# A change to a kernel

A Trainium2 kernel in raw Bass. Each change is traced through the code before it is run; then its result is given, and at the end why.

## The inputs

From the reference program:

~~~python
kernel_name = 'mk_flamingo_gated_d4_seqx_r8_9f570c'
~~~

The reference program's inputs, by name, type and shape:

~~~text
x: float32 [4, 512, 128]
ctx_1024: float32 [4, 154, 128]
mask_BxS2_bf1: bool [4, 154]
g_xattn: float32 [4]
g_ffn: float32 [4]
L0_xattn_Wq: float32 [128, 128]
L0_xattn_Wk: float32 [128, 128]
L0_xattn_Wv: float32 [128, 128]
L0_xattn_Wo: float32 [128, 128]
L0_xattn_q_norm_w: float32 [8]
L0_xattn_k_norm_w: float32 [8]
L0_ffn_gate_w: float32 [128, 8]
L0_ffn_gate_b: float32 [8]
L0_ffn_w1: float32 [8, 128, 512]
L0_ffn_b1: float32 [8, 512]
L0_ffn_w2: float32 [8, 512, 128]
L0_ffn_b2: float32 [8, 128]
L1_xattn_Wq: float32 [128, 1024]
L1_xattn_bq: float32 [1024]
L1_xattn_Wk: float32 [128, 1024]
L1_xattn_bk: float32 [1024]
L1_xattn_Wv: float32 [128, 1024]
L1_xattn_bv: float32 [1024]
L1_xattn_Wo: float32 [1024, 128]
L1_xattn_bo: float32 [128]
L1_xattn_ln_gamma: float32 [128]
L1_xattn_ln_beta: float32 [128]
L1_ffn_gate_w: float32 [128, 8]
L1_ffn_gate_up_w: float32 [8, 128, 512]
L1_ffn_down_w: float32 [8, 256, 128]
L2_xattn_Wq: float32 [128, 128]
L2_xattn_bq: float32 [128]
L2_xattn_Wk: float32 [128, 128]
L2_xattn_bk: float32 [128]
L2_xattn_Wv: float32 [128, 128]
L2_xattn_bv: float32 [128]
L2_xattn_Wo: float32 [128, 128]
L2_xattn_bo: float32 [128]
L2_ffn_w_ln1: float32 [128]
L2_ffn_Wq: float32 [128, 1024]
L2_ffn_Wkva: float32 [128, 48]
L2_ffn_Wkvb: float32 [16, 512]
L2_ffn_Wo: float32 [1024, 128]
L2_ffn_w_ln2: float32 [128]
L2_ffn_Wgate: float32 [128, 8]
L2_ffn_expert_bias: float32 [8]
L2_ffn_Wg: float32 [8, 128, 64]
L2_ffn_Wu: float32 [8, 128, 64]
L2_ffn_Wd: float32 [8, 64, 128]
L2_ffn_sWg: float32 [1, 128, 64]
L2_ffn_sWu: float32 [1, 128, 64]
L2_ffn_sWd: float32 [1, 64, 128]
L3_xattn_wq: float32 [8, 8]
L3_xattn_bq: float32 [8]
L3_xattn_wk: float32 [8, 8]
L3_xattn_bk: float32 [8]
L3_xattn_wv: float32 [8, 8]
L3_xattn_bv: float32 [8]
L3_xattn_wo: float32 [128, 128]
L3_xattn_bo: float32 [128]
L3_ffn_gate_w: float32 [16, 128]
L3_ffn_w_gate_up: float32 [16, 128, 128]
L3_ffn_w_down: float32 [16, 64, 128]
L3_ffn_shared_w_gate: float32 [352, 128]
L3_ffn_shared_w_up: float32 [352, 128]
L3_ffn_shared_w_down: float32 [128, 352]
L3_ffn_shared_gate_w: float32 [1, 128]
~~~

## The kernel

This version passes the check below. Parts that the changes do not touch are left out, as marked.

~~~python
from contextlib import ExitStack
import concourse.bass as bass
from concourse import mybir
import numpy as np
F32 = mybir.dt.float32
BF16 = mybir.dt.bfloat16
U8 = mybir.dt.uint8
ALU = mybir.AluOpType
ACT = mybir.ActivationFunctionType
X_AXIS = mybir.AxisListType.X
P = 128
D = 128
B = 4
SEQ = 512
QT = SEQ // P
NT = B * QT
CTX = 154
KC = CTX // 2
H = 16
# ... lines 20 to 23 left out
class Core:
# ... lines 25 to 27 left out
        self.stat = self.sb("stat", [P, NT, 2])
# ... lines 29 to 48 left out
        self.x1 = self.sb("x1", [P, NT, D])
        self.psum = ctx.enter_context(nc.psum_tensor("psum", [P, 8, 512], F32))
    def sb(self, name, shape, dt=F32):
        return self.ctx.enter_context(self.nc.sbuf_tensor(name, shape, dt))
    def sem(self, name):
        return self.ctx.enter_context(self.nc.semaphore(name))
def setup(core, io, loads, first):
    nc = core.nc
    with ExitStack() as scope:
        ctx_rows = scope.enter_context(nc.sbuf_tensor("ctx_rows", [KC, 2 * B, D], F32))
        parts = scope.enter_context(nc.sbuf_tensor("setup_parts", [P, NT, 6], F32))
# ... lines 60 to 155 left out
    def step(self, ins):
        self.n += 1
        ins.then_inc(self.sem, 1)
        return self.n
    def done(self, n=None):
        self.eng.wait_ge(self.sem, at(self.trip, self.per, self.n if n is None else n))
    def close(self):
        assert self.n == self.per, f"{self.n} steps a trip, not {self.per}"
def rows_rstd(core, name, dve_sem, act_sem, rms=False):
# ... lines 165 to 180 left out
def wide_attention(core, L, w, gate, loaded, n_loads, late_loads, slots_out, slots_gate, grouped):
    nc, psum = core.nc, core.psum
    DK, G = 64, 2
# ... lines 184 to 188 left out
    scale = float(DK) ** -0.5
# ... lines 190 to 193 left out
    with ExitStack() as scope:
        def sb(name, shape, dt=F32):
            return scope.enter_context(nc.sbuf_tensor(f"{L}_{name}", shape, dt))
# ... lines 197 to 212 left out
        parts = sb("parts", [P, QT, 6])
        mv = sb("mv", [P, QT, 2])
# ... lines 215 to 223 left out
        with nc.Block() as block:
# ... lines 225 to 275 left out
                    nc.tensor.matmul(psum[:, bank, :], w["wq"][:, g * P:(g + 1) * P], xnT[:], start=True, stop=True).then_inc(s["q_ps"], 1)
# ... lines 277 to 511 left out
            def _(dve):
                v = Steps(dve, s["vec"], 0, 0)
                def summed(b):
                    dve.wait_ge(back[b], 16 * 2 * QT)
                    pairs = results[b].rearrange("p (k d) -> p k d", d=D)
# ... lines 517 to 524 left out
                def normed(b):
                    dve.wait_ge(s["rsd"], b + 1)
                    v.step(nc.vector.reciprocal(core.rstd[:, b * QT:(b + 1) * QT], core.std[:, b * QT:(b + 1) * QT]))
                    v.done()
                    if b >= 3:
                        dve.wait_ge(s["yr"], b - 2)
                    for t in range(QT):
                        n = b * QT + t
                        ins = nc.vector.tensor_scalar(xn[:, b % 3, t, :], core.resid[:, n, :], core.stat[:, n, 0:1], core.rstd[:, n:n + 1],
                                                      ALU.subtract, ALU.mult)
                    ins.then_inc(s["xn"], 1)
# ... lines 536 to 565 left out
                def finished(b, part):
                    if part == 0:
                        dve.wait_ge(s["op"], NG * (b + 1))
                        nc.vector.tensor_tensor(y[:], psum[:, OUT, :].rearrange("p (t d) -> p t d", d=D), xn[:, b % 3], ALU.add).then_inc(s["yr"], 1)
                        dve.wait_ge(s["yr"], b + 1)
                        for t in range(QT):
                            v.step(nc.vector.bn_stats(parts[:, t, :], y[:, t, :]))
                        v.done()
                        for t in range(QT):
                            v.step(nc.vector.bn_aggr(mv[:, t, :], parts[:, t, :]))
                        v.done()
                        nc.vector.tensor_scalar(sdv[:], mv[:, :, 1], LN_EPS, None, ALU.add).then_inc(s["yvar"], 1)
                    if part == 1:
                        dve.wait_ge(s["ysd"], b + 1)
                        v.step(nc.vector.reciprocal(sdv[:], sdv[:]))
                        v.done()
                        for t in range(QT):
                            v.step(nc.vector.tensor_scalar(y[:, t, :], y[:, t, :], mv[:, t, 0:1], sdv[:, t:t + 1], ALU.subtract, ALU.mult))
                        v.done()
                        v.step(nc.vector.tensor_tensor(y[:], y[:], w["gamma"][:].unsqueeze(1).to_broadcast([P, QT, D]), ALU.mult))
                        v.done()
                        v.step(nc.vector.tensor_tensor(y[:], y[:], w["beta"][:].unsqueeze(1).to_broadcast([P, QT, D]), ALU.add))
                        v.done()
                    if part == 2:
                        add_rows(core, v, b, y[:].rearrange("p t d -> p (t d)"), gate, y)
                        keep_rows(core, v, b, y, parts, mv)
# ... lines 592 to 647 left out
def add_rows(core, v, b, src, gate, new, base=None):
    rb = core.resid[:, bass.ds(b * QT, QT), :].rearrange("p t d -> p (t d)") if base is None else base
    v.step(core.nc.vector.scalar_tensor_tensor(out=new[:].rearrange("p t d -> p (t d)"), in0=src,
                                               scalar=1.0 if gate is None else core.gate[:, gate:gate + 1],
                                               in1=rb, op0=ALU.mult, op1=ALU.add))
    v.done()
def keep_rows(core, v, b, new, parts, mv, dest=None):
    nc = core.nc
    rb = (dest or core.resid)[:, bass.ds(b * QT, QT), :].rearrange("p t d -> p (t d)")
    for t in range(QT):
        v.step(nc.vector.bn_stats(parts[:, t, :], new[:, t, :]))
    v.done()
    v.step(nc.vector.tensor_scalar(rb, new[:].rearrange("p t d -> p (t d)"), 1.0, None, ALU.mult))
    for t in range(QT):
        v.step(nc.vector.bn_aggr(mv[:, t, :], parts[:, t, :]))
    v.done()
    v.step(nc.vector.tensor_scalar(core.stat[:, bass.ds(b * QT, QT), :], mv[:], 1.0, None, ALU.mult))
    v.done()
# ... lines 666 to 670 left out
KH = KP // 2
PART = 32
PAD_PENALTY = -1e30
def narrow_attention(core, L, w, gate, kind, loaded, n_loads, late_loads=(), router=None, dispatch=None, pending=None):
    nc, psum = core.nc, core.psum
    rope, masked, plain = kind == "rope", kind == "mask", kind == "plain"
    DK, NG, QB = 8, 4, 3
    MAIN, SLOTS = 128, 5
    UNITS, WIDE = 12, 136
    TAILS = CTX - MAIN
    LANES, OUT, SUMS = 2, 6, 7
    scale = 128.0 ** -0.5 if plain else float(DK) ** -0.5
# ... lines 683 to 693 left out
    with ExitStack() as scope:
        def sb(name, shape, dt=F32):
            return scope.enter_context(nc.sbuf_tensor(f"{L}_{name}", shape, dt))
# ... lines 697 to 710 left out
        parts = sb("parts", [P, QT, 6])
        mv = sb("mv", [P, QT, 2])
        new = oT[:].rearrange("p (t d) -> p t d", d=D)
# ... lines 714 to 718 left out
        if rope:
# ... lines 720 to 729 left out
            wq = core.x1[:, 13, :]
        else:
            wqp = sb("wqp", [P, NG, DK, NG])
            wq = wqp[:].rearrange("p j d c -> p (j d c)")
# ... lines 734 to 749 left out
        if dispatch:
            first_rows = xn[:].rearrange("p f t d -> p (f t) d")
            turned = [rb[:].rearrange("p a b -> p (a b)"), qf[:].rearrange("p t h d -> p (t h d)")]
            tmp = work_tiles(ra[:].rearrange("p a b -> p (a b)"), 2 * QT, dispatch.E)
# ... lines 754 to 760 left out
        def rotated(on, v, x, rows, root, cs, sn, done):
            n = x.shape[1]
            shape, half = [rows, n, NG, DK * NG], DK * NG // 2
# ... lines 764 to 780 left out
        with nc.Block() as block:
# ... lines 782 to 833 left out
            def _(pool):
# ... lines 835 to 841 left out
                    nc.gpsimd.tensor_copy(wqp[:], w["wq"][:].rearrange("p (c j d) -> p j d c", c=NG, j=NG)).then_inc(s["prep"], 1)
                nc.gpsimd.memset(kc[:, :, CTX:KP], 0.0).then_inc(s["k_zero"], 1)
                nc.gpsimd.memset(k4[:], 0.0).then_inc(s["k_zero"], 1)
                if rope:
                    for k, n in enumerate(("kn", "qn")):
                        rows, part = (KH, P)[k], DK // 2
                        cos, sin, cs, sn, wn = (w["kcos"], w["ksin"], kc_t, ks_t, w["kn"]) if k == 0 else (w["qcos"], w["qsin"], qc_t, qs_t, w["qn"])
# ... lines 849 to 891 left out
            def _(pe):
# ... lines 893 to 931 left out
                def first_scores(m):
# ... lines 933 to 945 left out
                    _, half, _, off, count, _ = unit(2 * m)
# ... lines 947 to 955 left out
                def scores(f, i0, i1):
                    if f >= B:
                        return
                    for i in range(i0, i1):
                        n = UNITS * f + i
                        _, half, h, off, count, bank = unit(n)
# ... lines 962 to 1155 left out
            def _(act):
# ... lines 1157 to 1218 left out
                nc.scalar.activation(vz[:].rearrange("p f e -> p (f e)"), core.oneb[:, 0:1].to_broadcast([P, B * NG * WIDE]), ACT.Copy,
                                     scale=0.0).then_inc(s["vz_zero"], 1)
# ... lines 1221 to 1296 left out
            def _(dve):
# ... lines 1298 to 1307 left out
                def normed(f):
                    if f >= B:
                        return
                    if pending and f >= 2:
                        own = slice(f * QT, (f + 1) * QT)
                        dve.wait_ge(late["late_sd"], f - 1)
                        v.step(nc.vector.reciprocal(core.rstd[:, own], core.std[:, own]))
                        v.done()
                    if f >= 2:
                        dve.wait_ge(s["xt_ps"], f - 1)
                    for t in range(QT):
                        n = f * QT + t
                        ins = nc.vector.tensor_scalar(xns[f][:, t, :], core.resid[:, n, :], core.stat[:, n, 0:1], core.rstd[:, n:n + 1],
                                                      ALU.subtract, ALU.mult)
                    ins.then_inc(s["xn"], 1)
# ... lines 1323 to 1345 left out
                def squares(x, rows, root):
                    n = x.shape[1]
                    tmp = ra[0:rows].rearrange("p h d -> p (h d)")[:, 0:n * D]
# ... lines 1349 to 1374 left out
                def maxima(f, i0, i1):
                    if f >= B:
                        return
                    for i in range(i0, i1):
                        n = UNITS * f + i
                        _, half, h, off, count, bank = unit(n)
# ... lines 1381 to 1396 left out
                        nc.vector.tensor_tensor(oT[:, cols], ov[:, cols], rsum[:, cols], ALU.mult).then_inc(s["on"], 1)
# ... lines 1398 to 1495 left out
class Router:
    def __init__(self, core, scope, L, w, E, loaded, n_loads, extra=None, x1=None):
        self.core, self.nc, self.w, self.E = core, core.nc, w, E
        self.loaded, self.n_loads = loaded, n_loads
        self.extra, self.x1 = extra, x1
# ... lines 1501 to 1503 left out
        def sb(name, shape, dt=F32):
            return scope.enter_context(core.nc.sbuf_tensor(f"{L}_{name}", shape, dt))
# ... lines 1506 to 1522 left out
        core, s = self.core, self.s
# ... lines 1524 to 1541 left out
        nc, core, at0 = self.nc, self.core, 0 if rstd is self.rstd0 else f * QT
# ... lines 1543 to 1602 left out
def experts(router, L, w, gate, units, loaded, n_loads, final=None):
    core, E, extra, x1 = router.core, router.E, router.extra, router.x1
    nc, psum = core.nc, core.psum
# ... lines 1606 to 1608 left out
    FRONT, TURN, LOGITS, TOP1 = 0, 0, 1, 2
# ... lines 1610 to 1616 left out
    with ExitStack() as scope:
        def sb(name, shape, dt=F32):
            return scope.enter_context(nc.sbuf_tensor(f"{L}_{name}", shape, dt))
# ... lines 1620 to 1631 left out
        new = sb("new", [P, QT, D])
        last_rows = [new, sb("new1", [P, QT, D])] if final is not None else []
        parts = sb("parts", [P, QT, 6])
        mv = sb("mv", [P, QT, 2])
        half = sb("half", [P, 2, SEQ])
# ... lines 1637 to 1641 left out
        with nc.Block() as block:
# ... lines 1643 to 1652 left out
                nc.gpsimd.tensor_copy(identb[:], core.ident[:]).then_inc(s["const"], 1)
                nc.gpsimd.tensor_tensor(picked[:, 0, :], core.ident[0:K3, 0:NC], core.ident[0:K3, NC:2 * NC], ALU.add).then_inc(s["sel"], 1)
                pool.wait_ge(s["sel"], 1)
                nc.gpsimd.tensor_tensor(picked[:, 1, :], picked[:, 0, :], core.ident[0:K3, 2 * NC:K3], ALU.add).then_inc(s["const"], 1)
                pool.wait_ge(s["const"], 2)
                nc.gpsimd.tensor_copy(wide[:], picked[:, 1, :].unsqueeze(2).to_broadcast([K3, NC, 64])).then_inc(s["const"], 1)
                if extra == "sigmoid":
                    nc.gpsimd.tensor_copy(alone[:], picked[:, 1, E:E + 1].to_broadcast([K3, P])).then_inc(s["const"], 1)
            @block.tensor
            def _(pe):
# ... lines 1663 to 1671 left out
                def up(n):
# ... lines 1673 to 1678 left out
                    nc.tensor.matmul(psum[0:rows, 2 * (n % 2) + 1, :], wu, xnT[b % 2][:], start=True, stop=True).then_inc(s["up"], 1)
# ... lines 1680 to 1688 left out
                def down(n):
# ... lines 1690 to 1694 left out
                    nc.tensor.matmul(psum[:, OUT, :], wd, hid[0:rows, n % 3, :], start=(u == 0), stop=(u == NU - 1)).then_inc(s["down"], 1)
# ... lines 1696 to 1762 left out
            def _(dve):
# ... lines 1764 to 1794 left out
                def product(n):
                    u = n % NU
                    _, _, rows, col, _ = units[u]
                    up = psum[0:rows, 2 * (n % 2) + 1, :]
# ... lines 1799 to 1811 left out
                def finished(b):
                    dve.wait_ge(s["out"], b + 1)
                    rows = psum[:, RESULT, :]
                    if final is None:
                        if b:
                            dve.wait_ge(s["sum"], b)
                        nc.vector.tensor_tensor(acc[:].rearrange("p t d -> p (t d)"), rows,
                                                x1[:, b * QT:(b + 1) * QT, :].rearrange("p t d -> p (t d)"), ALU.add).then_inc(s["sum"], 1)
                        dve.wait_ge(s["sum"], b + 1)
                        update_rows(core, v, b, acc[:].rearrange("p t d -> p (t d)"), gate, new, parts, mv)
                    else:
                        if b >= 2:
                            dve.wait_ge(stored[b - 2], 16)
                        nc.vector.scalar_tensor_tensor(out=last_rows[b % 2][:].rearrange("p t d -> p (t d)"), in0=rows, scalar=core.gate[:, gate:gate + 1],
                                                       in1=core.resid[:, b * QT:(b + 1) * QT, :].rearrange("p t d -> p (t d)"),
                                                       op0=ALU.mult, op1=ALU.add).then_inc(s["ready"], 1)
# ... lines 1828 to 1847 left out
class Dispatch:
    GROUPS = ((0, 8), (8, 12), (12, 16))
    HOSTED = 5
    def __init__(self, core, scope, L, w, loaded, n_loads, capacity, slots_in, zeroed):
        self.core, self.nc, self.w = core, core.nc, w
# ... lines 1853 to 1858 left out
        def sb(name, shape, dt=F32):
            return scope.enter_context(core.nc.sbuf_tensor(f"{L}_{name}", shape, dt))
# ... lines 1861 to 1865 left out
        self.before = sb("before", [P, 3, E], BF16)
# ... lines 1867 to 1869 left out
        self.to = sb("to", [P, 2, NT], mybir.dt.uint32)
# ... lines 1871 to 1886 left out
    def spread(self, k):
        t0, t1 = self.GROUPS[k]
        self.nc.vector.tensor_scalar(self.core.std[:, t0:t1], self.core.stat[:, t0:t1, 1], LN_EPS, None, ALU.add).then_inc(self.s["var"], 1)
    def spread_root(self, act, k):
        t0, t1 = self.GROUPS[k]
        act.wait_ge(self.s["var"], k + 1)
        self.nc.scalar.activation(self.core.std[:, t0:t1], self.core.std[:, t0:t1], ACT.Sqrt).then_inc(self.s["sd"], 1)
    def front(self, dve, v, k, rows):
        t0, t1 = self.GROUPS[k]
        core = self.core
# ... lines 1897 to 1911 left out
    def logits(self, pe, k, rowsT, bank):
        t0, t1 = self.GROUPS[k]
# ... lines 1914 to 1919 left out
    def logits_in(self, dve, k, lg, bank):
        t0, t1 = self.GROUPS[k]
# ... lines 1922 to 1925 left out
    def best(self, dve, v, k, lg, tmp):
        nc, s, E = self.nc, self.s, self.E
        t0, t1 = self.GROUPS[k]
# ... lines 1929 to 1963 left out
    def ranks(self, pe, k, bank):
        t0, t1 = self.GROUPS[k]
# ... lines 1966 to 1974 left out
    def place(self, dve, v, k, tmp, bank):
        nc, s, E = self.nc, self.s, self.E
        t0, t1 = self.GROUPS[k]
# ... lines 1978 to 2006 left out
def work_tiles(flat, n, E):
    tmp, o = {}, 0
    for name, width in (("lg", n * E), ("lg2", n * E), ("eq", n * E), ("score", n * E), ("kept", n * E), ("slot", n * E)):
        tmp[name] = flat[:, o:o + width].rearrange("p (t e) -> p t e", e=E)
        o += width
    for name in ("oh", "chosen"):
        tmp[name] = flat[:, o:o + 2 * n * E].rearrange("p (r t e) -> p r t e", r=2, e=E)
        o += 2 * n * E
    for name in ("top", "number"):
        tmp[name] = flat[:, o:o + 2 * n].rearrange("p (r t) -> p r t", r=2)
# ... lines 2017 to 2019 left out
def sparse_experts(dispatch, L, w, loaded, n_loads, b2, slots_out):
    core, capacity, slots_in = dispatch.core, dispatch.capacity, dispatch.slots_in
    nc, psum = core.nc, core.psum
    E, NC = 8, 4
    SLOTS = E * capacity
    UNITS = SLOTS // SEQ
    TILES = [(m, min(P, capacity - m * P)) for m in range((capacity + P - 1) // P)]
    LOGITS, RANK = 4, 5
    TURN, DOWN, UP = (0, 4), (1, 2), (5, 6, 7, 3)
# ... lines 2029 to 2033 left out
    with ExitStack() as scope:
        def sb(name, shape, dt=F32):
            return scope.enter_context(nc.sbuf_tensor(f"{L}_{name}", shape, dt))
# ... lines 2037 to 2044 left out
        tmp = [None] + [work_tiles(x, QT, E) for x in work]
        wt = core.slot_wt
        with nc.Block() as block:
# ... lines 2048 to 2065 left out
            def _(pe):
# ... lines 2067 to 2073 left out
                def up(e):
# ... lines 2075 to 2081 left out
                def down(e):
# ... lines 2083 to 2121 left out
            def _(dve):
# ... lines 2123 to 2139 left out
                for e in range(E + 1):
# ... lines 2141 to 2145 left out
                    if e:
                        dve.wait_ge(s["down"], e)
# ... lines 2148 to 2153 left out
class Grouped:
    TILES = 23
    ROOM = 24
    def __init__(self, core, scope, L, w, loaded, n_loads, slots_in, zeroed):
        self.core, self.nc, self.w = core, core.nc, w
# ... lines 2159 to 2163 left out
        def sb(name, shape, dt=F32):
            return scope.enter_context(core.nc.sbuf_tensor(f"{L}_{name}", shape, dt))
        self.rev = sb("rev", [P, E])
        self.step = sb("step", [P, E])
# ... lines 2168 to 2176 left out
        self.to = core.slot_of
# ... lines 2178 to 2185 left out
    def constants(self, pool):
        s, E = self.s, self.E
        for e in range(E):
            pool.memset(self.rev[:, e:e + 1], float(E - e)).then_inc(s["const"], 1)
            pool.memset(self.step[:, e:e + 1], float(P * e)).then_inc(s["const"], 1)
            if e:
                pool.memset(self.low[:, e, 0:e], 1.0).then_inc(s["const"], 1)
            pool.memset(self.low[:, e, e:E], 0.0).then_inc(s["const"], 1)
        pool.memset(self.tri[:], 1.0).then_inc(s["const"], 1)
        pool.iota(self.order[:], [[1, self.ROOM]], base=0, channel_multiplier=0).then_inc(s["const"], 1)
        pool.wait_ge(s["const"], self.N_CONST - 1)
        pool.affine_select(out=self.tri[:], in_=self.tri[:], compare_op=ALU.is_ge, fill=0.0, base=0,
                           pattern=[[1, P]], channel_multiplier=-1).then_inc(s["const"], 1)
    def spread(self, k):
        t0 = 2 * QT * k
        own = slice(t0, t0 + 2 * QT)
        self.nc.vector.tensor_scalar(self.core.std[:, own], self.core.stat[:, own, 1], LN_EPS, None, ALU.add).then_inc(self.s["var"], 1)
# ... lines 2203 to 2207 left out
        core, k = self.core, b // 2
# ... lines 2209 to 2223 left out
    def rows_out(self, act, b, to, bank):
        act.wait_ge(self.s["xt_ps"], b + 1)
        self.nc.scalar.activation(to, self.core.psum[:, bank, :], ACT.Copy).then_inc(self.s["xt"], 1)
# ... lines 2227 to 2235 left out
    def best(self, dve, v, k, r, bank):
# ... lines 2237 to 2239 left out
        if r == 0:
            dve.wait_ge(s["const"], self.N_CONST)
# ... lines 2242 to 2264 left out
        nc.vector.tensor_tensor(self.gap[:, n * k:n * (k + 1)], self.top[:, 0, :], self.top[:, 1, :], ALU.subtract).then_inc(s["gap"], 1)
# ... lines 2266 to 2275 left out
    def place(self, dve, v, k, bank):
        nc, s, E, n = self.nc, self.s, self.E, 2 * QT
        ranks = self.rank[:, 0:n * E].rearrange("p (t e) -> p t e", e=E)
        count = self.rank[:, n * E:(n + 1) * E]
        part = self.work[:, 0:n * E].rearrange("p (a b) -> p a b", b=E)
# ... lines 2281 to 2302 left out
        nc.vector.tensor_copy(self.to[:, :, n * k:n * (k + 1)], self.top[:]).then_inc(s["slot"], 1)
    def table(self, dve, v, k):
        nc, E, R = self.nc, self.E, self.ROOM
        shape = [1, R, E]
        part = self.work[0:1, 0:R * E].rearrange("p (i e) -> p i e", e=E)
# ... lines 2308 to 2329 left out
def weighted(core, v, got, b):
    pairs = got.rearrange("p (k d) -> p k d", d=D)
    own = core.slot_wt[:, b * QT:(b + 1) * QT, :].rearrange("p t r -> p (t r)")
    v.step(core.nc.vector.tensor_tensor(pairs, pairs, own.unsqueeze(2).to_broadcast([P, 2 * QT, D]), ALU.mult))
    v.done()
# ... lines 2335 to 2337 left out
def grouped_experts(grouped, L, w, gate, loaded, n_loads, slots_out):
    core, nc, slots_in = grouped.core, grouped.core.nc, grouped.slots_in
    psum, g = core.psum, grouped.s
    TILES, F = grouped.TILES, 256
    GROUPS, QUADS = 2, (grouped.TILES + 3) // 4
    STEPS = TILES + 3
    ADD_AT = (11, 12, 13, 19, 20, 21)
    TURN, UP, HT, Y, ROUTE = 0, (1, 2), (3, 4), (5, 6), 7
# ... lines 2346 to 2354 left out
    with ExitStack() as scope:
        def sb(name, shape, dt=F32):
            return scope.enter_context(nc.sbuf_tensor(f"{L}_{name}", shape, dt))
# ... lines 2358 to 2366 left out
        new = sb("new", [P, QT, D])
        parts = sb("parts", [P, QT, 6])
        mv = sb("mv", [P, QT, 2])
        wt = core.slot_wt
        with nc.Block() as block:
# ... lines 2372 to 2393 left out
            def _(pool):
# ... lines 2395 to 2397 left out
                for b in range(2):
                    for x in range(2 * QT):
# ... lines 2400 to 2403 left out
                        nc.gpsimd.indirect_dma_start(out=got[:, b, x * D:(x + 1) * D], out_offset=None, in_=slots_out[0],
                                                     in_offset=bass.IndirectOffsetOnAxis(grouped.to[:, r, n:n + 1], 0)).then_inc(back[b], 16)
            @block.tensor
            def _(pe):
# ... lines 2408 to 2415 left out
                def up(i):
# ... lines 2417 to 2421 left out
                    nc.tensor.matmul(psum[:, UP[i % len(UP)], :], xsT[:, q % 2, t * P:(t + 1) * P],
                                     w["gu"][:, bass.ds(expert[i], 1), :].rearrange("p a f -> p (a f)"), start=True, stop=True).then_inc(s["up"], 1)
# ... lines 2424 to 2430 left out
                def down(i):
# ... lines 2432 to 2438 left out
                    last.then_inc(s["down"], 1)
# ... lines 2440 to 2462 left out
            def _(act):
                def turned(q):
                    act.wait_ge(s["st_ps"], q + 1)
                    if q >= 2:
                        last = (q - 2) // QUADS * TILES + min((q - 2) % QUADS * 4 + 4, TILES)
                        act.wait_ge(s["up"], last)
                    m = in_quad(q) * P
                    nc.scalar.activation(xsT[:, q % 2, 0:m], psum[:, TURN, 0:m], ACT.Copy).then_inc(s["st"], 1)
                def silu(i):
                    act.wait_ge(s["up"], i + 1)
# ... lines 2473 to 2475 left out
                def hidden_out(i):
                    act.wait_ge(s["ht_ps"], i + 1)
                    if i >= 2:
                        act.wait_ge(s["down"], i - 1)
                    nc.scalar.activation(hidT[:, i % 2, :], psum[:, HT[i % len(HT)], 0:F], ACT.Copy).then_inc(s["ht"], 1)
# ... lines 2481 to 2485 left out
                for k in range(GROUPS):
                    if k:
                        turned(k * QUADS)
                    for x in range(STEPS):
# ... lines 2490 to 2496 left out
                        if k == 0 and x == 9:
                            act.wait_ge(g["gap"], 2)
                            nc.scalar.activation(grouped.gap[:], grouped.gap[:], ACT.Tanh, scale=0.5).then_inc(s["th"], 1)
            @block.vector
            def _(dve):
# ... lines 2502 to 2507 left out
                def results(q):
                    last = q // QUADS * TILES + min(q % QUADS * 4 + 4, TILES)
                    dve.wait_ge(s["down"], last)
# ... lines 2511 to 2514 left out
                def added(b, part):
# ... lines 2516 to 2519 left out
                    if part == 1:
                        halves = got[:, b].rearrange("p (t r d) -> p t r d", r=2, d=D)
                        nc.vector.tensor_tensor(new[:], halves[:, :, 0, :], halves[:, :, 1, :], ALU.add).then_inc(s["summed"], 1)
# ... lines 2523 to 2551 left out
def causal_attention(core, L, w, x1, loaded, n_loads, router):
    nc, psum = core.nc, core.psum
    DK, NOPE, ROPE, R = 64, 32, 32, 16
    KEY = ROPE + R
    NG, NQUAD, HB = 8, 4, 4
    UNITS = 5
    PER = NQUAD * UNITS
    N = B * PER
    LAG = 3
    RING = 4
    TURN, VAL, IN = 4, 6, 7
    FRONT = 20
# ... lines 2564 to 2569 stand in the diff
        "var", "sd", "vec", "gvec", "rv", "rms", "const", "wqn", "wt_ps", "wt", "wa_ps", "wp", "wo_ps", "wvo", "xr", "fp", "fr", "krot",
        "qd", "qp", "sc", "mx", "ex", "rs", "nm", "tr", "pt", "pv", "o", "out", "yr")}
    def unit(i):
        return i // PER, i % PER // UNITS, i % UNITS
    def count(k):
        return REAL * (k // FRONT) + k % FRONT - (k % FRONT > 11)
    def front_bank(k):
        return (IN + count(k)) % 8 if k < AHEAD else IN
    with ExitStack() as scope:
        def sb(name, shape, dt=F32):
            return scope.enter_context(nc.sbuf_tensor(f"{L}_{name}", shape, dt))
# ... lines 2581 to 2584 left out
        xr = sb("xr", [P, QT, D])
        xrT = sb("xrT", [P, SEQ])
        new = sb("new", [P, QT, D])
# ... lines 2588 to 2590 left out
        wqn = sb("wqn", [P, H, NOPE])
        wqnT = sb("wqnT", [P, NQUAD, P])
        wkT = sb("wkT", [P, NQUAD, 2 * R])
        wabs = sb("wabs", [P, H, KEY])
        wvo = sb("wvo", [P, NQUAD, D])
        pr = sb("pr", [P, RING, 2 * SEQ])
# ... lines 2597 to 2624 stand in the diff
            v.step(on.tensor_tensor(a[3], x1_, w["cos"][:], ALU.mult))
# ... lines 2626 to 2633 stand in the diff
            @block.gpsimd
            def _(pool):
                v = Steps(pool, s["gvec"], 0, 0)
                pool.wait_ge(loaded, 16 * n_loads)
                nc.gpsimd.tensor_scalar(wqn[:], w["wq"][:].rearrange("p (h e) -> p h e", e=DK)[:, :, 0:NOPE], scale, None,
                                        ALU.mult).then_inc(s["wqn"], 1)
                nc.gpsimd.memset(wkT[:], 0.0).then_inc(s["const"], 1)
# ... lines 2641 to 2647 stand in the diff
                pool.wait_ge(s["fr"], count(10))
                turn_queries(nc.gpsimd, v, rope_g, QT - 1).then_inc(s["qp"], 1)
                for n in range(N):
                    b, c, u = unit(n)
# ... lines 2652 to 2663 left out
                        ins = nc.gpsimd.tensor_tensor(x[:, :, 3 * P:], x[:, :, 3 * P:], inv[:, 2:4].unsqueeze(2).to_broadcast([P, 2, P]), ALU.mult)
                    ins.then_inc(s["nm"], 1)
                    k = AHEAD + n
                    f, x = k // FRONT, k % FRONT
# ... lines 2668 to 2682 stand in the diff
                    f, x = k // FRONT, k % FRONT
                    if x == 11:
                        return
                    n = count(k)
                    out = psum[:, front_bank(k), :]
                    if k >= AHEAD:
                        pe.wait_ge(s["fr"], n)
                    elif n >= 8:
                        pe.wait_ge(s["fr"], n - 7)
                    if x == 0:
                        pe.wait_ge(s["xr"], f + 1)
                        for t in range(QT):
                            last = nc.tensor.transpose(out[:, t * P:(t + 1) * P], xr[:, t, :], core.ident[:])
                    elif x == 1:
                        pe.wait_ge(s["fr"], n)
                        for t in range(QT):
                            last = nc.tensor.matmul(out[:, t * KEY:(t + 1) * KEY], xrT[:, t * P:(t + 1) * P], w["wkva"][:, 0:KEY], start=True, stop=True)
                    elif x < 10:
                        if x == 2:
                            pe.wait_ge(s["wp"], 2)
                        t, h = (x - 2) // 2, (x - 2) % 2
                        last = nc.tensor.matmul(out[:, 0:8 * KEY], xrT[:, t * P:(t + 1) * P],
                                                wabs[:, 8 * h:8 * h + 8, :].rearrange("p h e -> p (h e)"), start=True, stop=True)
                    elif x == 10:
                        pe.wait_ge(s["krot"], f + 1)
                        for t in range(QT):
                            last = nc.tensor.transpose(out[:, t * P:(t + 1) * P], kpad[:, f % 2, t].rearrange("p j e -> p (j e)"), core.ident[:])
# ... lines 2710 to 2717 stand in the diff
                def scores(i):
                    b, c, u = unit(i)
                    bank = 2 * (i % 2)
                    k = FRONT * b + 12 + 2 * c + (u >= 2)
                    pe.wait_ge(s["fr"], count(k) + 1)
# ... lines 2723 to 2754 left out
                def turned(m):
# ... lines 2756 to 2758 left out
                    else:
                        pe.wait_ge(s["fr"], count(AHEAD))
# ... lines 2761 to 2763 left out
                def values(q):
# ... lines 2765 to 2768 left out
                    if b and c == 0:
                        pe.wait_ge(s["yr"], b)
# ... lines 2771 to 2776 left out
                def output(b):
                    pe.wait_ge(s["o"], NQUAD * (b + 1))
                    for c in range(NQUAD):
                        for t in range(QT):
                            last = nc.tensor.matmul(psum[:, VAL, t * P:(t + 1) * P], oT[:, c, t * P:(t + 1) * P], wvo[:, c, :],
# ... lines 2782 to 2795 left out
                        last = nc.tensor.matmul(psum[:, 2 + j, c * R:(c + 1) * R], wqnT[rows, c, :], wkT[rows, c, 0:R], start=True, stop=True)
                last.then_inc(s["wa_ps"], 1)
                for c in range(NQUAD):
                    for j in range(HB):
# ... lines 2800 to 2806 stand in the diff
                    front(k)
                for i in range(N + LAG + 3):
                    if i < N:
                        scores(i)
                    if 0 <= i - LAG < N:
                        turned(i - LAG)
                    if AHEAD + i < B * FRONT:
                        front(AHEAD + i)
                    q = (i - LAG - UNITS) // UNITS
                    if i - LAG - UNITS >= 0 and (i - LAG - UNITS) % UNITS == 0 and q < B * NQUAD:
                        values(q)
                    if i >= PER + LAG + 1 and (i - LAG - 1) % PER == 0:
                        output((i - LAG - 1) // PER - 1)
                    if i == NEXT + 8:
                        pe.wait_ge(s["fr"], count(B * FRONT))
                        router.rowsT(pe, 0, xr, IN)
                    if i == NEXT + 10:
                        router.logits(pe, 0, router.xnT, IN)
            @block.scalar
# ... lines 2826 to 2833 stand in the diff
                act.wait_ge(s["rv"], 1)
                nc.scalar.activation(ms[:], ms[:], ACT.Sqrt).then_inc(s["rms"], 1)
                act.wait_ge(s["wt_ps"], 2)
                nc.scalar.activation(wqnT[:].rearrange("p c d -> p (c d)"), psum[:, 0, :], ACT.Copy).then_inc(s["wt"], 1)
                act.wait_ge(s["wa_ps"], 1)
                for j in range(HB):
                    ins = nc.scalar.activation(wabs[:, j::HB, ROPE:KEY], psum[:, 2 + j, 0:NQUAD * R].rearrange("p (c r) -> p c r", r=R), ACT.Copy)
                ins.then_inc(s["wp"], 1)
                act.wait_ge(s["wo_ps"], 1)
                nc.scalar.activation(wvo[:].rearrange("p c d -> p (c d)"), psum[:, 6, :], ACT.Copy).then_inc(s["wvo"], 1)
                def front(k):
                    f, x = k // FRONT, k % FRONT
# ... lines 2846 to 2848 left out
                    act.wait_ge(s["fp"], count(k) + 1)
                    if x == 0:
                        ins = nc.scalar.activation(xrT[:], src, ACT.Copy)
# ... lines 2852 to 2858 left out
                    elif x == 10:
                        if f >= 2:
                            act.wait_ge(s["sc"], PER * (f - 1))
                        ins = nc.scalar.activation(kT[:, f % 2, :], src, ACT.Copy)
                    else:
                        g = x - 12
                        if f:
                            act.wait_ge(s["sc"], PER * (f - 1) + UNITS * (g // 2 + 1))
                        ins = nc.scalar.activation(qT[:, g, :], src, ACT.Copy)
                    ins.then_inc(s["fr"], 1)
# ... lines 2869 to 2885 left out
                def values(q):
# ... lines 2887 to 2889 left out
                    nc.scalar.activation(oT[:, q % NQUAD, :], psum[:, VAL, :], ACT.Copy).then_inc(s["o"], 1)
                for k in range(AHEAD):
                    front(k)
                for i in range(N + LAG + 3):
                    if i < N:
                        exps(i)
                    if AHEAD + i < B * FRONT:
                        front(AHEAD + i)
# ... lines 2898 to 2901 left out
                    q = (i - LAG - UNITS) // UNITS
                    if i - LAG - UNITS >= 0 and (i - LAG - UNITS) % UNITS == 0 and q < B * NQUAD:
                        values(q)
            @block.vector
            def _(dve):
                stats_v(dve)
                v = Steps(dve, s["vec"], 0, 0)
                v.step(nc.vector.tensor_tensor(ms[:], core.stat[:, :, 1], core.rstd[:], ALU.mult))
                v.done()
# ... lines 2911 to 2930 stand in the diff
                    dve.wait_ge(s["sc"], i + 1)
                    if i >= RING:
                        dve.wait_ge(s["ex"], i - RING + 1)
                    src = psum[:, bank:bank + 2, :]
                    to = negmax[:, i % RING]
                    if u == 4:
                        ins = nc.vector.tensor_reduce(to, src.rearrange("p j k -> p (j k)").rearrange("p (a k) -> p a k", k=2 * P),
                                                      X_AXIS, ALU.max, negate=True)
                    elif u % 2 == 0:
                        ins = nc.vector.tensor_reduce(to[:, 0:2], src, X_AXIS, ALU.max, negate=True)
                    else:
                        nc.vector.tensor_reduce(to[:, 0:2], src[:, :, 0:3 * P], X_AXIS, ALU.max, negate=True)
                        ins = nc.vector.tensor_reduce(to[:, 2:4], src[:, :, 3 * P:SEQ], X_AXIS, ALU.max, negate=True)
# ... lines 2944 to 2960 left out
                        ins = nc.vector.tensor_copy(pT[:, q % 2, 7 if t == 3 else 0, heads, :], src[:, :, 3 * P:SEQ])
                    ins.then_inc(s["pt"], 1)
                def inverted(n):
                    b, c, u = unit(n)
# ... lines 2965 to 2977 stand in the diff
                    dve.wait_ge(s["fr"], 2 + 2 * (t + 1))
                    turn_queries(nc.vector, v, rope_d, t).then_inc(s["qd"], 1)
                    dve.wait_ge(s["qd"], t + 1)
                for i in range(N + LAG + 3):
                    if i < N:
                        maxima(i)
                    if 0 <= i - LAG < N:
                        turned(i - LAG)
                    if 0 <= i - 1 < N:
                        inverted(i - 1)
                    if i == NEXT:
                        router.spread(dve, v)
                    if i == NEXT + 6:
                        dve.wait_ge(s["fp"], count(FRONT * (B - 1)) + 1)
# ... lines 2992 to 3009 stand in the diff
    with ExitStack() as ctx:
        core = Core(nc, ctx)
        loads, late_loads, layers = [], [], []
        def load(L, w, sem, name, shape, src, dt=F32, dst=None):
# ... lines 3014 to 3055 left out
        core.arena = core.sb("expert_arena", [P, 2 * 8 * 512])
        core.arena_used = 0
# ... lines 3058 to 3072 left out
        core.projections = core.sb("projections", [P, 4, H * 64])
        for k, n in enumerate(("q", "k", "v")):
            w["w" + n] = View(core.projections[:, k, :])
            load(L, w, sem, "w" + n, [D, H * 64], io[f"L1_xattn_W{n}"])
# ... lines 3077 to 3093 left out
        core.spare = w["gu"], w["dn"]
# ... lines 3095 to 3119 left out
        x1 = core.x1
        L, w, sem = "L2a", {}, core.sem("L2a_loaded")
        n0 = len(loads) + len(late_loads)
        load(L, w, sem, "wq", [P, H * 64], io["L2_ffn_Wq"])
# ... lines 3124 to 3127 left out
        load(L, w, sem, "cos", [P, QT, 16], io["scos"])
        load(L, w, sem, "sin", [P, QT, 16], io["ssin"])
# ... lines 3130 to 3180 left out
        setup(core, io, [x for x in loads if x[3] == 0], first)
# ... lines 3182 to 3249 left out
~~~

## The check

Each version is built for the chip and then run in the instruction-level simulator with its race detector on. The run must end, and the outputs must be finite and agree with the reference within bounds. A version can fail by a data race, a semaphore race, a deadlock, NaN or inf, wrong values, a read of memory that it has not written, or a refusal by the build. The simulator fills memory that was never written with NaN and refuses most reads of bytes that still belong to an earlier tile.

## Change 1, to the kernel above

~~~diff
--- before.py
+++ after.py
@@ -2564,6 +2564,8 @@
     AHEAD = 14
     REAL = FRONT - 1
     SPOT = [0, 3, 6, 7]
+    POOL_TURNS, VEC_TURNS = {3: 0, 7: 2}, {6: (1, 0), 7: (1, 1), 10: (3, 0), 11: (3, 1)}
+    LEAD = 6
     NEXT = (B - 1) * PER
     scale = float(DK) ** -0.5
     s = {n: nc.alloc_semaphore(f"{L}_{n}") for n in (
@@ -2597,28 +2599,32 @@
         pT = sb("pT", [P, 2, 10, HB, P])
         negmax = sb("negmax", [P, RING, 4])
         total = sb("total", [P, RING, 4])
-        rope_d = sb("rope_d", [P, 4, H, ROPE // 2])
-        rope_g = sb("rope_g", [P, 4, H, ROPE // 2])
+        rope_d = sb("rope_d", [P, 2, H, ROPE])
+        rope_g = sb("rope_g", [P, 2, H, ROPE])
+        nsin = sb("nsin", [P, QT, ROPE // 2])
         parts = sb("parts", [P, QT, 6])
         mv = sb("mv", [P, QT, 2])
         ms = sb("ms", [P, NT])
         future = sb("future", [P, 2, P], BF16)
         stats_v, stats_s = rows_rstd(core, L, s["var"], s["sd"])
-        def turn_queries(on, v, tmp, t):
+        def turn_queries(on, v, tmp, t, parts=(0, 1)):
+            half = ROPE // 2
             x = qpad[:, t, :, 0:ROPE]
-            x0, x1_ = x[:, :, 0::2], x[:, :, 1::2]
-            cos = w["cos"][:, t, :].unsqueeze(1).to_broadcast([P, H, ROPE // 2])
-            sin = w["sin"][:, t, :].unsqueeze(1).to_broadcast([P, H, ROPE // 2])
-            v.step(on.tensor_tensor(tmp[:, 0], x0, cos, ALU.mult))
-            v.step(on.tensor_tensor(tmp[:, 1], x1_, sin, ALU.mult))
-            v.step(on.tensor_tensor(tmp[:, 2], x0, sin, ALU.mult))
-            v.step(on.tensor_tensor(tmp[:, 3], x1_, cos, ALU.mult))
-            v.done()
-            on.tensor_tensor(x0, tmp[:, 0], tmp[:, 1], ALU.subtract)
-            return on.tensor_tensor(x1_, tmp[:, 2], tmp[:, 3], ALU.add)
+            pairs = x.rearrange("p h (a e) -> p h a e", a=2)
+            cos = w["cos"][:, t, :].unsqueeze(1).unsqueeze(1).to_broadcast([P, H, 2, half])
+            up = w["sin"][:, t, :].unsqueeze(1).to_broadcast([P, H, half])
+            down = nsin[:, t, :].unsqueeze(1).to_broadcast([P, H, half])
+            if 0 in parts:
+                v.step(on.tensor_tensor(tmp[:, 0].rearrange("p h (a e) -> p h a e", a=2), pairs, cos, ALU.mult))
+                v.step(on.tensor_tensor(tmp[:, 1, :, 0:half], x[:, :, half:ROPE], down, ALU.mult))
+            if 1 in parts:
+                v.step(on.tensor_tensor(tmp[:, 1, :, half:ROPE], x[:, :, 0:half], up, ALU.mult))
+                v.done()
+                return on.tensor_tensor(x, tmp[:, 0], tmp[:, 1], ALU.add)
         def turn_keys(on, v, tmp, f):
+            half = ROPE // 2
             x0, x1_ = krow[:, :, R:KEY:2], krow[:, :, R + 1:KEY:2]
-            a = [tmp[:, n, 0:QT, :] for n in range(4)]
+            a = [tmp[:, 0, QT * n:QT * (n + 1), 0:half] for n in range(4)]
             v.step(on.tensor_tensor(a[0], x0, w["cos"][:], ALU.mult))
             v.step(on.tensor_tensor(a[1], x1_, w["sin"][:], ALU.mult))
             v.step(on.tensor_tensor(a[2], x0, w["sin"][:], ALU.mult))
@@ -2626,8 +2632,8 @@
             v.done()
             for j in range(2):
                 to = kpad[:, f % 2, :, j, :]
-                on.tensor_tensor(to[:, :, 0:ROPE:2], a[0], a[1], ALU.subtract)
-                on.tensor_tensor(to[:, :, 1:ROPE:2], a[2], a[3], ALU.add)
+                on.tensor_tensor(to[:, :, 0:half], a[0], a[1], ALU.subtract)
+                on.tensor_tensor(to[:, :, half:ROPE], a[2], a[3], ALU.add)
                 ins = on.tensor_scalar(to[:, :, ROPE:KEY], krow[:, :, 0:R], 1.0, None, ALU.mult)
             return ins
         with nc.Block() as block:
@@ -2641,7 +2647,8 @@
                 nc.gpsimd.memset(future[:], 0.0).then_inc(s["const"], 1)
                 nc.gpsimd.memset(kpad[:], 0.0).then_inc(s["const"], 1)
                 nc.gpsimd.memset(qpad[:, :, :, KEY:DK], 0.0).then_inc(s["const"], 1)
-                pool.wait_ge(s["const"], 4)
+                nc.gpsimd.tensor_scalar(nsin[:], w["sin"][:], -1.0, None, ALU.mult).then_inc(s["const"], 1)
+                pool.wait_ge(s["const"], 5)
                 nc.gpsimd.affine_select(out=future[:], in_=future[:], compare_op=ALU.is_ge, fill=-1e30, base=0,
                                         pattern=[[0, 2], [-1, P]], channel_multiplier=1).then_inc(s["const"], 1)
                 router.constants(nc.gpsimd)
@@ -2668,15 +2675,16 @@
                     if f < B and f:
                         if x == 1:
                             pool.wait_ge(s["fr"], count(k) + 1)
-                            pool.wait_ge(s["qp"], QT * (f - 1) + 1)
+                            pool.wait_ge(s["qp"], 2 * (f - 1) + 1)
                             if f >= 2:
                                 pool.wait_ge(s["pv"], NQUAD * (f - 1))
                             turn_keys(nc.gpsimd, v, rope_g, f).then_inc(s["krot"], 1)
-                        if x in (3, 5, 7, 9):
-                            pool.wait_ge(s["fr"], count(k) + 1)
+                        if x in POOL_TURNS:
+                            t = POOL_TURNS[x]
+                            pool.wait_ge(s["fr"], count(FRONT * f + 3 + 2 * t) + 1)
                             pool.wait_ge(s["krot"], f + 1)
-                            pool.wait_ge(s["qp"], QT * (f - 1) + (x - 3) // 2 + 1)
-                            turn_queries(nc.gpsimd, v, rope_g, (x - 3) // 2).then_inc(s["qp"], 1)
+                            pool.wait_ge(s["qp"], 2 * (f - 1) + t // 2 + 1)
+                            turn_queries(nc.gpsimd, v, rope_g, t).then_inc(s["qp"], 1)
             @block.tensor
             def _(pe):
                 def front(k):
@@ -2710,8 +2718,8 @@
                     else:
                         g = x - 12
                         if g == 0:
-                            pe.wait_ge(s["qd"], QT - 1)
-                            pe.wait_ge(s["qp"], QT * f + 1)
+                            pe.wait_ge(s["qd"], QT - 1 + 2 * f)
+                            pe.wait_ge(s["qp"], 1 + 2 * f)
                         for t in range(QT):
                             last = nc.tensor.transpose(out[:, t * P:(t + 1) * P], qpad[:, t, 2 * g:2 * g + 2, :].rearrange("p h e -> p (h e)"), core.ident[:])
                     last.then_inc(s["fp"], 1)
@@ -2800,7 +2808,7 @@
                         rows = slice(32 * j, 32 * j + 32)
                         last = nc.tensor.matmul(psum[rows, 6, c * P:(c + 1) * P], wkT[rows, c, :], w["wo"][rows, c, :], start=True, stop=True)
                 last.then_inc(s["wo_ps"], 1)
-                pe.wait_ge(s["const"], 5)
+                pe.wait_ge(s["const"], 6)
                 for k in range(AHEAD):
                     if k == 9:
                         pe.wait_ge(s["wvo"], 1)
@@ -2826,8 +2834,9 @@
             def _(act):
                 stats_s(act)
                 act.wait_ge(loaded, 16 * n_loads)
-                nc.scalar.activation(wabs[:, :, 0:ROPE], w["wq"][:].rearrange("p (h e) -> p h e", e=DK)[:, :, NOPE:DK], ACT.Copy,
-                                     scale=scale).then_inc(s["wp"], 1)
+                rope_cols = w["wq"][:].rearrange("p (h e) -> p h e", e=DK)[:, :, NOPE:DK]
+                nc.scalar.activation(wabs[:, :, 0:ROPE // 2], rope_cols[:, :, 0::2], ACT.Copy, scale=scale)
+                nc.scalar.activation(wabs[:, :, ROPE // 2:ROPE], rope_cols[:, :, 1::2], ACT.Copy, scale=scale).then_inc(s["wp"], 1)
                 act.wait_ge(s["const"], 1)
                 act.wait_ge(s["wt_ps"], 1)
                 nc.scalar.activation(wkT[:, :, 0:R], psum[:, 1, 0:NQUAD * R].rearrange("p (c r) -> p c r", r=R), ACT.Copy).then_inc(s["wt"], 1)
@@ -2911,20 +2920,39 @@
                 v.step(nc.vector.tensor_tensor(ms[:], ms[:], core.rstd[:], ALU.mult))
                 v.done()
                 nc.vector.tensor_scalar(ms[:], ms[:], LN_EPS, None, ALU.add).then_inc(s["rv"], 1)
-                def normed(f):
-                    for t in range(QT):
+                def normed(f, t0, t1):
+                    for t in range(t0, t1):
                         n = f * QT + t
                         v.step(nc.vector.tensor_scalar(y[:, f % 3, t, :], core.resid[:, n, :], core.stat[:, n, 0:1], core.rstd[:, n:n + 1],
                                                        ALU.subtract, ALU.mult))
+                def weighted(f, t0, t1):
                     v.done()
-                def weighted(f):
                     if f:
                         dve.wait_ge(s["fp"], count(FRONT * (f - 1)) + 1)
-                    for t in range(QT):
+                    for t in range(t0, t1):
                         n = f * QT + t
                         ins = nc.vector.scalar_tensor_tensor(out=xr[:, t, :], in0=y[:, f % 3, t, :], scalar=ms[:, n:n + 1], in1=w["ln1"][:],
                                                              op0=ALU.mult, op1=ALU.mult)
-                    ins.then_inc(s["xr"], 1)
+                    if t1 == QT:
+                        ins.then_inc(s["xr"], 1)
+                def finished(b, part):
+                    if part == 0:
+                        dve.wait_ge(s["out"], b + 1)
+                        nc.vector.scalar_tensor_tensor(out=new[:].rearrange("p t d -> p (t d)"), in0=psum[:, VAL, :], scalar=1.0,
+                                                       in1=y[:, b % 3].rearrange("p t d -> p (t d)"), op0=ALU.mult, op1=ALU.add).then_inc(s["yr"], 1)
+                    if part == 1:
+                        dve.wait_ge(s["yr"], b + 1)
+                        for t in range(QT):
+                            v.step(nc.vector.bn_stats(parts[:, t, :], new[:, t, :]))
+                    if part == 2:
+                        v.done()
+                        v.step(nc.vector.tensor_scalar(x1[:, b * QT:(b + 1) * QT, :], new[:], 1.0, None, ALU.mult))
+                        for t in range(QT):
+                            v.step(nc.vector.bn_aggr(mv[:, t, :], parts[:, t, :]))
+                    if part == 3:
+                        v.done()
+                        v.step(nc.vector.tensor_scalar(core.stat[:, b * QT:(b + 1) * QT, :], mv[:], 1.0, None, ALU.mult))
+                        v.done()
                 def maxima(i):
                     b, c, u = unit(i)
                     bank = 2 * (i % 2)
@@ -2965,13 +2993,12 @@
                     m = 2 if u in (0, 2) else 4
                     dve.wait_ge(s["ex"], n + 1)
                     nc.vector.reciprocal(total[:, n % RING, 0:m], total[:, n % RING, 0:m]).then_inc(s["rs"], 1)
-                normed(0)
+                normed(0, 0, QT)
                 dve.wait_ge(s["rms"], 1)
                 v.step(nc.vector.reciprocal(ms[:], ms[:]))
-                v.done()
-                weighted(0)
+                weighted(0, 0, QT)
                 dve.wait_ge(s["fr"], 2)
-                dve.wait_ge(s["const"], 5)
+                dve.wait_ge(s["const"], 6)
                 turn_keys(nc.vector, v, rope_d, 0).then_inc(s["krot"], 1)
                 dve.wait_ge(s["krot"], 1)
                 for t in range(QT - 1):
@@ -2992,18 +3019,26 @@
                         router.front_first(dve, v, xr)
                     if i in (NEXT + 10, NEXT + 11):
                         router.best(dve, v, 0, i - NEXT - 10, IN)
-                    f, x = (AHEAD + i + 3) // FRONT, (AHEAD + i + 3) % FRONT
-                    if 1 <= f < B and x == 0:
-                        normed(f)
-                    if 1 <= f < B and x == 2:
-                        weighted(f)
-                    if i >= PER + LAG + 2 and (i - LAG - 2) % PER == 0:
-                        b = (i - LAG - 2) // PER - 1
-                        dve.wait_ge(s["out"], b + 1)
-                        nc.vector.scalar_tensor_tensor(out=new[:].rearrange("p t d -> p (t d)"), in0=psum[:, VAL, :], scalar=1.0,
-                                                       in1=y[:, b % 3].rearrange("p t d -> p (t d)"), op0=ALU.mult, op1=ALU.add).then_inc(s["yr"], 1)
-                        dve.wait_ge(s["yr"], b + 1)
-                        keep_rows(core, v, b, new, parts, mv, dest=x1)
+                    for f in range(1, B):
+                        t = i - (FRONT * f - AHEAD - LEAD)
+                        if 0 <= t - 1 < QT:
+                            weighted(f, t - 1, t)
+                        if 0 <= t < QT:
+                            normed(f, t, t + 1)
+                    f, x = (AHEAD + i) // FRONT, (AHEAD + i) % FRONT
+                    if 1 <= f < B and x in VEC_TURNS:
+                        t, part = VEC_TURNS[x]
+                        if part == 0:
+                            dve.wait_ge(s["fr"], count(FRONT * f + 3 + 2 * t) + 1)
+                            dve.wait_ge(s["qd"], QT - 1 + 2 * (f - 1) + t // 2)
+                            turn_queries(nc.vector, v, rope_d, t, (0,))
+                        else:
+                            turn_queries(nc.vector, v, rope_d, t, (1,)).then_inc(s["qd"], 1)
+                    b, part = (i - LAG - 2) // PER - 1, (i - LAG - 2) % PER
+                    if b >= 0 and part < 4:
+                        finished(b, part)
+                for part in range(1, 4):
+                    finished(B - 1, part)
 def row(ap):
     return ap.rearrange("(a n) -> a n", a=1)
 def build(nc, io):
~~~

### Trace

1. Hunks in the diff's order.
 - Constants: `POOL_TURNS`, `VEC_TURNS`, `LEAD`.
 - Tiles: `rope_d` and `rope_g` reshaped, `nsin` added. `turn_queries` and `turn_keys` rewritten, with kpad in half-split order.
 - Pool: `nsin` is a new `const` increment, so the wait goes 4 to 5. New `qp` schedule.
 - PE: waits on `qd`, `qp` and `const` renumbered.
 - ACT: the rope columns of `wabs` are written in two copies.
 - DVE: `normed` and `weighted` per row tile; `finished` in four parts; `keep_rows` removed; DVE turns tiles 1 and 3; `const` wait 6.

2. Tile sizes. `rope_*` was 4·16·16 floats and is 2·16·32, both 4096 B per partition. `nsin` adds 4·16·4 = 256 B. The total cannot be formed from the printed lines, and growth is small.

3. Is the rotation still the same function? `wabs[:, :, 0:16]` takes the even rope columns and 16:32 the odd ones, so `x[0:half]` is x0 and `x[half:]` is x1. `tmp[:, 0]` is x·cos on both halves. `tmp[:, 1, :, 0:half]` is x1·(−sin), and the other half is x0·sin. The sum is x0cos − x1sin and x1cos + x0sin. Keys still read interleaved `krow`, and write the same two results to `0:half` and `half:ROPE`. The 48-column dot product therefore pairs matching components. `ROPE:KEY` is unchanged on both sides.

4. Key scratch: `tmp[:, 0, QT*n:QT*(n+1), 0:half]` for n=0..3 covers heads 0..15, four disjoint blocks of [P,4,16], equal to the shape of `w["cos"]`. In bounds.

5. Operand shapes: `pairs`, `tmp[:, 0]` and `cos` are all [P,16,2,16], a partition dim and three free dims. The 2×16 pair is contiguous in the first two, and the two broadcast dims of `cos` both step 0. The Trainium skill's page on DVE scalar operands names three 3-D patterns for this form. Partitions come from dim 0 only. All operands are SBUF fp32 starting at partition 0, legal on DVE and Pool.

6. Who writes `nsin` first? Pool does, after `pool.wait_ge(loaded, ...)`, as `const` increment 5. Pool waits `const` 5 before going on. DVE waits 6 before its first turn. The `const` order is wkT, future, kpad, qpad tail, nsin, affine_select, so PE's 6 still includes the mask's last write. ACT's `const` 1 is still wkT. Any other wait on `const` lies in left-out lines.

7. `wabs`: the first rope copy carries no increment, the second gives `wp` 1, and the later copies give `wp` 2. PE waits `wp` 2. ACT is strict FIFO by the Trainium skill's PSUM page, and the regions are disjoint. Covered.

8. `qp` values. The initial turn of tile 3 gives 1. For f=1, at x=3 (n=9), t=0: waits `fr` ≥ count(23)+1 = 23 and `qp` ≥ 1, gives 2. At x=7 (n=13), t=2: waits count(27)+1 and `qp` ≥ 2, gives 3. For f=2 the keys at x=1 wait 2·1+1 = 3, so `rope_g` is free; the queries then wait `krot` 3, which frees the key scratch. f=3 ends at 7. PE at g==0 waits 1+2f: 1, 3, 5, 7. Exact.

9. `qd` values. Startup turns of tiles 0..2 give 3. f=1: t=1 at x=6 (i=12) waits `qd` ≥ 3+0+0 = 3; part 1 at i=13 gives 4. t=3 at x=10 (i=16) waits 3+0+1 = 4; part 1 at i=17 gives 5. PE waits 3+2f = 5. f=2 starts with 5 and ends with 7; f=3 ends with 9 at i=57. Exact. The four query tiles of a block are shared out as 0, 2 and 1, 3, each once.

10. Can these waits lock? DVE at i=12 needs `fr` ≥ count(25)+1 = 25. `front(25)` runs on PE and ACT at i=11, needing exps(11), whose maximum DVE gave earlier. At i=16 it needs `front(29)`, placed at i=15. PE's `front(32)` at i=18 needs DVE's part from i=17, which depends on scores(17) and turned(14), both issued by PE earlier. Pool's share comes at n=13, dependent on `rs` from DVE's i=14. No cycle appears.

11. Does splitting a turn over two trips leave a hazard? Part 0 writes tmp[:, 0] and the first half of tmp[:, 1]; part 1 writes the other half, then `v.done()` waits for every step so far, before the in-place add over `x`. Other DVE work in between does not touch `rope_d`. ACT may overwrite qpad for the next f only after `fp` of a later front, which PE issues after its transposes; that ordering holds as `front` waits `fp` count(k)+1.

12. `normed`/`weighted`: t = i − (20f − 20). f=1: normed at i=0..3, weighted at i=1..4; f=2 at 20..24; f=3 at 40..44. Each weighted begins with `v.done()`, so it sees its y row. Overwriting `xr` waits `fp` ≥ count(20(f−1))+1: 1, 20, 39, which are the transposes at startup, i=6 and i=26. `xr` rises once, at t1==QT, before PE's `front(20f)` at i=6, 26, 46. The three earlier row writes have no increment of their own, but DVE is strict FIFO and the last one's increment follows them.

13. Startup drops a `v.done()` after `normed(0)` and one after the reciprocal of `ms`. `weighted(0, 0, QT)` opens with `v.done()`, covering both.

14. y reuse: `normed(3)` writes y slot 0 at i=40; `finished(0,0)` read it at i=25, and part 1 waited `yr` 1. Slots 1 and 2 are never rewritten.

15. `finished`: part 0 at i=25, 45, 65, 85; the loop ends at i=85, so the tail runs parts 1..3 for b=3. Part 1 waits `yr`, part 2's `v.done()` covers bn_stats before bn_aggr, and part 3's covers `mv` and the x1 copy. Is VAL reused too soon? PE waits `yr` ≥ b, and the increment still sits on the reading instruction.

16. Does the router see late rows? `router.spread` at i=60 comes after block 1's part 3 at i=48. Block 2 lands at i=65..68, slightly later than before; the router calls printed near there are for group 0, and their bodies are left out. Its use of `xr` from i=66 waits `fp` for front(60).

17. Nothing found breaks. The riskiest new access is DVE's split turn of qpad tiles 1 and 3 against PE's transposes, closed by `pe.wait_ge(s["qd"], QT - 1 + 2 * f)`. Residual doubt lies in left-out waits on `const` and in SBUF room for 256 bytes. The forecast is a pass.

Verdict before the run: it passes the check (chance of passing: 85 in 100).

### Result

The version passed the check. It also gave the right result on a Trainium2 chip.

## Why change 1 passed

A near version deadlocked:

~~~text
DeadlockException: Deadlock detected!
simulate(): machine quiescent with 31 timeline(s) still parked — deadlock:
  core 0 I-10583: parked on SemWait { wait: SyncWait { sync_type: semaphore, id: 158, ant_name: Some("L2a_rs"), wait_mode: sem_ge_imm, wait_value: Some(11), wait_reg: None }, receive_overhead_ns: 35 }
  core 0 I-11154: parked on SemWait { wait: SyncWait { sync_type: semaphore, id: 161, ant_name: Some("L2a_pt"), wait_mode: sem_ge_imm, wait_value: Some(9), wait_reg: None }, receive_overhead_ns: 29 }
[cut]
~~~

From that version to this one:

~~~diff
--- before.py
+++ after.py
@@ -2565,5 +2565,5 @@
     REAL = FRONT - 1
     SPOT = [0, 3, 6, 7]
-    POOL_TURNS, VEC_TURNS = {3: 0, 7: 2}, {4: (1, 0), 5: (1, 1), 8: (3, 0), 9: (3, 1)}
+    POOL_TURNS, VEC_TURNS = {3: 0, 7: 2}, {6: (1, 0), 7: (1, 1), 10: (3, 0), 11: (3, 1)}
     LEAD = 6
     NEXT = (B - 1) * PER
~~~

The tightest place is the DVE wait before a split query turn: `dve.wait_ge(s["fr"], count(FRONT * f + 3 + 2 * t) + 1)`. DVE is in order, so this wait must name a front copy that ACT can finish without a later DVE maximum. For f=1, t=1 it is `fr` ≥ 25, given by `front(25)`. ACT issues that in trip 11, after `exps(11)`, which needs the maximum DVE makes in trip 11.

`VEC_TURNS` has x=6, so DVE waits in trip 12, after `maxima(11)`. For t=3, x=10 puts the wait in trip 16, while `front(29)` belongs to trip 15. Later blocks repeat this with period 20.

The near version has x=4. DVE waits for the same 25 in trip 10, before `maxima(11)`: DVE waits for ACT's `front(25)`, ACT for DVE's maximum. The message fits. By the end of trip 10 `inverted(9)` has brought `L2a_rs` to 10, and `turned(7)` has brought `L2a_pt` to 8; the parked waits want 11 and 9, both from trip 11. The two printed timelines are likely victims, the first likely Pool; DVE's own wait is cut from the message. The deciding rule, in-order engine programs with an acyclic wait graph, comes from the code's loop order; the skill page gives the VectorE and ScalarE queues as strict FIFO.

The trace in hindsight. The forecast was right. Step 10 decided it: it placed DVE's wait for `fr` 25 in trip 12 and `front(25)` in trip 11, "needing exps(11), whose maximum DVE gave earlier", and likewise `front(29)` in trip 15 against the wait in trip 16. That is exactly the margin the near version lacks. Step 17 ranked the split turn of qpad as riskiest, though the near run points to the wait in step 10. Steps 6, 10 and 16 rest partly on left-out lines: other `const` waits, ACT's `exps` and the router bodies. The result settles the doubts about the build accepting the operands and the extra 256 bytes, and about the renumbered `const` waits in this version.

To carry over. When work that waits for another engine's result is moved between trips of a software-pipelined loop, find the trip in which that result is issued and what it needs from the waiting engine in that same trip; the wait must come after that.
